# A change to a kernel

A Trainium2 kernel in raw Bass. Each change is traced through the code before it is run; then its result is given, and at the end why.

## The inputs

The reference program's inputs, by name, type and shape:

~~~text
r_dense_features: float32 [512, 128]
ids: int32 [512, 26]
tbl_0: float32 [1000, 128]
tbl_1: float32 [12500, 128]
tbl_2: float32 [1250, 128]
tbl_3: float32 [1000, 128]
tbl_4: float32 [1000, 128]
tbl_5: float32 [1000, 128]
tbl_6: float32 [125000, 128]
tbl_7: float32 [1000, 128]
tbl_8: float32 [1250, 128]
tbl_9: float32 [12500, 128]
tbl_10: float32 [1250, 128]
tbl_11: float32 [1000, 128]
tbl_12: float32 [12500, 128]
tbl_13: float32 [12500, 128]
tbl_14: float32 [12500, 128]
tbl_15: float32 [1000, 128]
tbl_16: float32 [12500, 128]
tbl_17: float32 [1000, 128]
tbl_18: float32 [1000, 128]
tbl_19: float32 [1000, 128]
tbl_20: float32 [12500, 128]
tbl_21: float32 [1000, 128]
tbl_22: float32 [1250, 128]
tbl_23: float32 [1250, 128]
tbl_24: float32 [1250, 128]
tbl_25: float32 [1250, 128]
W_top1: float32 [607, 512]
b_top1: float32 [512]
W_top2: float32 [512, 256]
b_top2: float32 [256]
W_top3: float32 [256, 1]
~~~

## The kernel

This version passes the check below.

~~~python
from contextlib import ExitStack
import concourse.bass as bass
from concourse import mybir
BATCH = 512
FEATURES = 26
DIM = 128
TILE = 128
TILES = BATCH // TILE
HIDDEN1 = 512
HIDDEN2 = 256
SLOT_PITCH = 32
ONEHOT_TABLES = [0, 3, 4, 5, 7]
ONEHOT_ROWS = 1000
SLOTS = FEATURES + 1
GATHERED_TABLES = [f for f in range(FEATURES) if f not in ONEHOT_TABLES]
N_ONEHOT = len(ONEHOT_TABLES)
N_GATHERED = len(GATHERED_TABLES)
DENSE_SLOT = N_ONEHOT
FIRST_GATHERED_SLOT = N_ONEHOT + 1
SLOT_FEATURE = ONEHOT_TABLES + [FEATURES] + GATHERED_TABLES
COLUMNS = SLOTS - 1
PAIR_CHUNKS = -(-COLUMNS // 4)
USED_CHUNKS = [2, 4, 5, 6]
def place_of(f, k):
    if k < 8:
        return 32 * (2 + k // 4) + 8 * (k % 4) + f, PAIR_CHUNKS - 1
    if 12 <= k < 16:
        return 32 * (k % 4) + 16 + f, 2
    return 32 * (k % 4) + f, k // 4
def dlrm_tower(nc, gather_ids, onehot_ids, row_numbers, tables, dense_t, w_pairs, w_dense_a, w_dense_b,
               b1, w2, b2, w3, identity, out):
    F32, I32 = mybir.dt.float32, mybir.dt.int32
    BF16 = mybir.dt.bfloat16
    ALU, ACT = mybir.AluOpType, mybir.ActivationFunctionType
    ROW_CHUNKS = -(-ONEHOT_ROWS // 128)
    LAST_ROWS = ONEHOT_ROWS - 128 * (ROW_CHUNKS - 1)
    PARTS = 3
    BATCH_T = 4
    BATCHES = -(-N_GATHERED // BATCH_T)
    BATCH_SIZE = [min(BATCH_T, N_GATHERED - BATCH_T * b) for b in range(BATCHES)]
    GROUP = 4
    PHASE = 8
    PHASES = TILE // GROUP // PHASE
    CHUNKS1 = HIDDEN1 // 128
    CHUNKS2 = HIDDEN2 // 128
    ctx = ExitStack()
    with ctx:
        def sb(name, shape, dt=F32):
            return ctx.enter_context(nc.sbuf_tensor(name, shape, dt))
        def pb(name, shape):
            return ctx.enter_context(nc.psum_tensor(name, shape, F32))
        def sem(name):
            return ctx.enter_context(nc.semaphore(name))
        gather_idx = sb("gather_idx", [128, TILES, N_GATHERED], I32)
        rows = sb("rows", [128, 2, N_GATHERED, DIM])
        embT = sb("embT", [128, BATCH, SLOT_PITCH])
        pairs = sb("pairs", [128, 2, PAIR_CHUNKS, TILE])
        ident = sb("ident", [128, 128])
        ids_i = sb("ids_i", [128, N_ONEHOT, BATCH], I32)
        row_no = sb("row_no", [128, ROW_CHUNKS])
        table = sb("table", [128, 2, ROW_CHUNKS, DIM])
        rest = sb("rest", [128, 2, ROW_CHUNKS, DIM])
        part = sb("part", [128, 2, PARTS, ROW_CHUNKS, DIM], BF16)
        onehot = sb("onehot", [128, 2, ROW_CHUNKS, BATCH], BF16)
        denseT = sb("denseT", [128, BATCH])
        wp = sb("wp", [128, len(USED_CHUNKS), HIDDEN1])
        wda = sb("wda", [128, HIDDEN1])
        wdb = sb("wdb", [128, HIDDEN1])
        w2s = sb("w2s", [128, CHUNKS1, HIDDEN2])
        w3s = sb("w3s", [128, CHUNKS2])
        b1s = sb("b1s", [128, CHUNKS1])
        b2s = sb("b2s", [128, CHUNKS2])
        h1 = sb("h1", [128, CHUNKS1, TILE])
        h2 = sb("h2", [128, CHUNKS2, TILE])
        y = sb("y", [1, BATCH])
        turned = [pb(f"turned{i}", [128, BATCH_T, TILE]) for i in range(2)]
        dots = [pb(f"dots{i}", [128, PHASE, 128]) for i in range(2)]
        mlp = [pb(f"mlp{i}", [128, 512]) for i in range(2)]
        selected = [dots[i][:, 0:4, :].rearrange("p a b -> p (a b)") for i in range(2)]
        gather_ids_loaded = sem("gather_ids_loaded")
        ident_loaded = sem("ident_loaded")
        row_no_loaded = sem("row_no_loaded")
        onehot_ids_loaded = [sem(f"onehot_ids_loaded{i}") for i in range(N_ONEHOT)]
        table_loaded = [sem(f"table_loaded{i}") for i in range(2)]
        mlp_loaded = sem("mlp_loaded")
        dense_loaded = sem("dense_loaded")
        gathered = [[sem(f"gathered{i}_{b}") for b in range(BATCHES)] for i in range(2)]
        pad_zeroed = sem("pad_zeroed")
        high_ready = sem("high_ready")
        rest_ready = sem("rest_ready")
        mid_ready = sem("mid_ready")
        low_ready = sem("low_ready")
        onehot_ready = sem("onehot_ready")
        table_selected = sem("table_selected")
        table_placed = [sem("table_placed_act"), sem("table_placed_dve")]
        slots_ready = sem("slots_ready")
        weights_added = sem("weights_added")
        transposed = sem("transposed")
        batch_placed = [sem("batch_placed_act"), sem("batch_placed_dve")]
        dots_done = sem("dots_done")
        dots_copied = [sem("dots_copied_act"), sem("dots_copied_dve")]
        folded = sem("folded")
        layer1_done = sem("layer1_done")
        h1_ready = [sem("h1_ready_act"), sem("h1_ready_dve")]
        layer2_done = sem("layer2_done")
        h2_ready = [sem("h2_ready_act"), sem("h2_ready_dve")]
        layer3_done = sem("layer3_done")
        y_ready = sem("y_ready")
        stored = sem("stored")
        PROLOGUE = []
        for i in range(max(N_ONEHOT, BATCHES)):
            if i < N_ONEHOT:
                PROLOGUE.append(("table", 0, i))
            if i < BATCHES:
                PROLOGUE.append(("batch", 0, i))
        STEADY = []
        for t in range(1, TILES):
            p = t - 1
            STEADY += [("dots", p, 0), ("dots", p, 1), ("batch", t, 0), ("dots", p, 2), ("dots", p, 3),
                       ("batch", t, 1), ("layer1", p, 0), ("batch", t, 2), ("layer2", p, 0),
                       ("batch", t, 3), ("layer3", p, 0), ("batch", t, 4), ("batch", t, 5)]
        t = TILES - 1
        EPILOGUE = [("dots", t, i) for i in range(PHASES)] + [("layer1", t, 0), ("layer2", t, 0), ("layer3", t, 0)]
        STEPS = PROLOGUE + STEADY + EPILOGUE
        def batch_no(t, b):
            return t * BATCHES + b
        def placed_by(engine, n):
            return (n + 1 - engine) // 2
        block = ctx.enter_context(nc.Block())
        @block.sync
        def _(sp):
            sp.dma_start(gather_idx[:, :, :], gather_ids).then_inc(gather_ids_loaded, 16)
            full = 128 * (ROW_CHUNKS - 1)
            for i in range(N_ONEHOT):
                if i >= 2:
                    sp.wait_ge(rest_ready, i - 1)
                sp.dma_start(table[:, i % 2, 0:ROW_CHUNKS - 1, :],
                             tables[ONEHOT_TABLES[i]][0:full, :].rearrange("(c p) d -> p c d", p=128)
                             ).then_inc(table_loaded[i % 2], 16)
                if i == 0:
                    sp.wait_ge(pad_zeroed, 1)
                sp.dma_start(table[0:LAST_ROWS, i % 2, ROW_CHUNKS - 1, :],
                             tables[ONEHOT_TABLES[i]][full:ONEHOT_ROWS, :]).then_inc(table_loaded[i % 2], 16)
                if i == 0:
                    sp.dma_start(row_no[:, :], row_numbers).then_inc(row_no_loaded, 16)
                sp.dma_start(ids_i[:, i, :], onehot_ids[i:i + 1, :].broadcast_to([128, BATCH])
                             ).then_inc(onehot_ids_loaded[i], 16)
                if i == 0:
                    sp.dma_start(ident[:, :], identity).then_inc(ident_loaded, 16)
                if i == 1:
                    sp.dma_start(denseT[:, :], dense_t).then_inc(dense_loaded, 16)
            for dst, src in ((wp[:, :, :], w_pairs), (wda[:, :], w_dense_a), (wdb[:, :], w_dense_b),
                             (b1s[:, :], b1), (w2s[:, :, :], w2), (b2s[:, :], b2), (w3s[:, :], w3)):
                sp.dma_start(dst, src).then_inc(mlp_loaded, 16)
            for t in range(TILES):
                for engine in range(2):
                    sp.wait_ge(dots_copied[engine], (t + 1) * PHASES)
                p = pairs[:, t % 2, :, :]
                for k in range(8):
                    to = 32 * (2 + k // 4) + 8 * (k % 4)
                    sp.dma_start(p[to:to + 8, PAIR_CHUNKS - 1, :],
                                 p[32 * (k % 4):32 * (k % 4) + 8, k // 4, :]).then_inc(folded, 16)
                for r in range(4):
                    sp.dma_start(p[32 * r + 16:32 * r + 32, 2, :],
                                 p[32 * r:32 * r + 16, 3, :]).then_inc(folded, 16)
            sp.wait_ge(y_ready, TILES)
            sp.dma_start(out, y[0:1, :]).then_inc(stored, 16)
            sp.wait_ge(stored, 16)
        FOLDS = 12
        MLP_LOADED = 7 * 16
        @block.gpsimd
        def _(pool):
            nc.gpsimd.memset(embT[:, :, SLOTS:SLOT_PITCH], 0.0).then_inc(slots_ready, 1)
            pool.wait_ge(gather_ids_loaded, 16)
            for t in range(TILES):
                for n in range(N_GATHERED):
                    b = n // BATCH_T
                    if t >= 2 and n % BATCH_T == 0:
                        pool.wait_ge(transposed, batch_no(t - 2, b) + 1)
                    pool.indirect_dma_start(
                        out=rows[:, t % 2, n, :], out_offset=None, in_=tables[GATHERED_TABLES[n]][:, :],
                        in_offset=bass.IndirectOffsetOnAxis(ap=gather_idx[:, t, n:n + 1], axis=0),
                    ).then_inc(gathered[t % 2][b], 16)
        def place_table(eng, copy, engine, i):
            eng.wait_ge(table_selected, i + 1)
            copy(embT[:, :, i], selected[i % 2][:, :]).then_inc(table_placed[engine], 1)
        def place_batch(eng, copy, engine, t, b):
            eng.wait_ge(transposed, batch_no(t, b) + 1)
            n, s = BATCH_SIZE[b], FIRST_GATHERED_SLOT + BATCH_T * b
            bank = turned[batch_no(t, b) % 2]
            copy(embT[:, t * TILE:(t + 1) * TILE, s:s + n].rearrange("p b s -> p s b"),
                 bank[:, 0:n, :]).then_inc(batch_placed[engine], 1)
        def copy_dots(eng, copy, engine, t, phase):
            n = t * PHASES + phase
            eng.wait_ge(dots_done, n + 1)
            if t >= 2 and phase == 0:
                eng.wait_ge(layer1_done, t - 1)
            for j in (2 * engine, 2 * engine + 1):
                block_of_j = dots[n % 2][32 * j:32 * j + 32, :, COLUMNS * j:COLUMNS * (j + 1)]
                for r in range(4):
                    c = -(-(COLUMNS - r) // 4)
                    s0 = phase * PHASE * GROUP + j
                    last = copy(
                        pairs[32 * r:32 * r + 32, t % 2, 0:c, s0:s0 + (PHASE - 1) * GROUP + 1:GROUP]
                        .rearrange("p c g -> p g c"),
                        block_of_j[:, :, r::4])
            last.then_inc(dots_copied[engine], 1)
        @block.scalar
        def _(act):
            def copy(dst, src):
                return nc.scalar.copy(dst, src)
            def split_high(i):
                act.wait_ge(table_loaded[i % 2], 32 * (i // 2 + 1))
                if i >= 2:
                    act.wait_ge(table_selected, i - 1)
                nc.scalar.copy(part[:, i % 2, 0, :, :], table[:, i % 2, :, :]).then_inc(high_ready, 1)
            def split_mid(i):
                act.wait_ge(rest_ready, i + 1)
                nc.scalar.copy(part[:, i % 2, 1, :, :], rest[:, i % 2, :, :]).then_inc(mid_ready, 1)
            def step(kind, t, i):
                if kind == "table" and i % 2 == 0:
                    place_table(act, copy, 0, i)
                elif kind == "batch" and batch_no(t, i) % 2 == 0:
                    place_batch(act, copy, 0, t, i)
                elif kind == "dots":
                    copy_dots(act, copy, 0, t, i)
                elif kind == "layer1":
                    if t == 0:
                        act.wait_ge(mlp_loaded, MLP_LOADED)
                    act.wait_ge(layer1_done, t + 1)
                    for m in range(2):
                        last = nc.scalar.activation(h1[:, m, :], mlp[0][:, m * TILE:(m + 1) * TILE], ACT.Relu,
                                                    bias=b1s[:, m:m + 1])
                    last.then_inc(h1_ready[0], 1)
                elif kind == "layer2":
                    act.wait_ge(layer2_done, t + 1)
                    nc.scalar.activation(h2[:, 0, :], mlp[0][:, 0:TILE], ACT.Relu,
                                         bias=b2s[:, 0:1]).then_inc(h2_ready[0], 1)
            split_high(0)
            done = 0
            for i in range(N_ONEHOT):
                if i + 1 < N_ONEHOT:
                    split_high(i + 1)
                split_mid(i)
                if i:
                    step(*PROLOGUE[done])
                    step(*PROLOGUE[done + 1])
                    done += 2
            for s in STEPS[done:]:
                step(*s)
        @block.vector
        def _(dve):
            def copy(dst, src):
                return nc.vector.tensor_copy(dst, src)
            def split_and_onehot(i):
                if i >= 2:
                    dve.wait_ge(table_selected, i - 1)
                dve.wait_ge(onehot_ids_loaded[i], 16)
                for c in range(ROW_CHUNKS):
                    last = nc.vector.tensor_scalar(onehot[:, i % 2, c, :], ids_i[:, i, :], row_no[:, c:c + 1],
                                                   None, ALU.is_equal)
                last.then_inc(onehot_ready, 1)
                dve.wait_ge(high_ready, i + 1)
                nc.vector.tensor_tensor(rest[:, i % 2, :, :], table[:, i % 2, :, :], part[:, i % 2, 0, :, :],
                                        ALU.subtract).then_inc(rest_ready, 1)
                dve.wait_ge(mid_ready, i + 1)
                nc.vector.tensor_tensor(part[:, i % 2, 2, :, :], rest[:, i % 2, :, :], part[:, i % 2, 1, :, :],
                                        ALU.subtract).then_inc(low_ready, 1)
            def step(kind, t, i):
                if kind == "table" and i % 2 == 1:
                    place_table(dve, copy, 1, i)
                elif kind == "batch" and batch_no(t, i) % 2 == 1:
                    place_batch(dve, copy, 1, t, i)
                elif kind == "dots":
                    copy_dots(dve, copy, 1, t, i)
                elif kind == "layer1":
                    dve.wait_ge(layer1_done, t + 1)
                    if t == 0:
                        dve.wait_ge(mlp_loaded, MLP_LOADED)
                    for m in range(2, 4):
                        last = nc.vector.tensor_scalar(h1[:, m, :], mlp[1][:, (m - 2) * TILE:(m - 1) * TILE],
                                                       b1s[:, m:m + 1], 0.0, ALU.add, ALU.max)
                    last.then_inc(h1_ready[1], 1)
                elif kind == "layer2":
                    dve.wait_ge(layer2_done, t + 1)
                    nc.vector.tensor_scalar(h2[:, 1, :], mlp[1][:, 0:TILE], b2s[:, 1:2], 0.0,
                                            ALU.add, ALU.max).then_inc(h2_ready[1], 1)
                elif kind == "layer3":
                    dve.wait_ge(layer3_done, t + 1)
                    nc.vector.tensor_copy(y[0:1, t * TILE:(t + 1) * TILE], mlp[0][0:1, 256:256 + TILE]
                                          ).then_inc(y_ready, 1)
            nc.vector.memset(table[:, :, ROW_CHUNKS - 1, :], 0.0).then_inc(pad_zeroed, 1)
            dve.wait_ge(row_no_loaded, 16)
            split_and_onehot(0)
            dve.wait_ge(dense_loaded, 16)
            nc.vector.tensor_copy(embT[:, :, DENSE_SLOT], denseT[:, :]).then_inc(slots_ready, 1)
            done = 0
            for i in range(1, N_ONEHOT):
                split_and_onehot(i)
                step(*PROLOGUE[done])
                step(*PROLOGUE[done + 1])
                done += 2
            dve.wait_ge(mlp_loaded, MLP_LOADED)
            nc.vector.tensor_tensor(wda[:, :], wda[:, :], wdb[:, :], ALU.add).then_inc(weights_added, 1)
            for s in STEPS[done:]:
                step(*s)
        @block.tensor
        def _(pe):
            def step(kind, t, i):
                if kind == "table":
                    pe.wait_ge(onehot_ready, i + 1)
                    if i >= 2:
                        pe.wait_ge(table_placed[i % 2], i // 2)
                    n = ROW_CHUNKS * PARTS
                    for m in range(n):
                        q, c = divmod(m, ROW_CHUNKS)
                        if c == 0:
                            pe.wait_ge((high_ready, mid_ready, low_ready)[q], i + 1)
                        last = nc.tensor.matmul(selected[i % 2][:, :], part[:, i % 2, q, c, :],
                                                onehot[:, i % 2, c, :], start=(m == 0), stop=(m == n - 1))
                    last.then_inc(table_selected, 1)
                elif kind == "batch":
                    n = batch_no(t, i)
                    if n == 0:
                        pe.wait_ge(ident_loaded, 16)
                    pe.wait_ge(gathered[t % 2][i], 16 * BATCH_SIZE[i] * (t // 2 + 1))
                    if n >= 2:
                        pe.wait_ge(batch_placed[n % 2], n // 2)
                    for m in range(BATCH_SIZE[i]):
                        last = nc.tensor.transpose(turned[n % 2][:, m, :], rows[:, t % 2, BATCH_T * i + m, :],
                                                   ident[:, :])
                    last.then_inc(transposed, 1)
                elif kind == "dots":
                    n = t * PHASES + i
                    if i == 0:
                        for engine in range(2):
                            pe.wait_ge(batch_placed[engine], placed_by(engine, batch_no(t + 1, 0)))
                            pe.wait_ge(table_placed[engine], placed_by(engine, N_ONEHOT))
                        pe.wait_ge(slots_ready, 2)
                    if n >= 2:
                        for engine in range(2):
                            pe.wait_ge(dots_copied[engine], n - 1)
                    for g in range(PHASE):
                        s = t * TILE + (i * PHASE + g) * GROUP
                        last = nc.tensor.matmul(dots[n % 2][:, g, 0:GROUP * COLUMNS], embT[:, s:s + GROUP, :],
                                                embT[:, s:s + GROUP, 1:SLOTS], start=True, stop=True)
                    last.then_inc(dots_done, 1)
                elif kind == "layer1":
                    if t == 0:
                        pe.wait_ge(mlp_loaded, MLP_LOADED)
                        pe.wait_ge(weights_added, 1)
                    if t >= 1:
                        pe.wait_ge(y_ready, t)
                    for m in range(CHUNKS1):
                        dst = mlp[m // 2][:, (m % 2) * TILE:(m % 2 + 1) * TILE]
                        cols = slice(128 * m, 128 * (m + 1))
                        nc.tensor.matmul(dst, wda[:, cols], denseT[:, t * TILE:(t + 1) * TILE],
                                         start=True, stop=False)
                        if m == 0:
                            for engine in range(2):
                                pe.wait_ge(dots_copied[engine], (t + 1) * PHASES)
                            pe.wait_ge(folded, (t + 1) * FOLDS * 16)
                        for u, c in enumerate(USED_CHUNKS):
                            last = nc.tensor.matmul(dst, wp[:, u, cols], pairs[:, t % 2, c, :],
                                                    start=False, stop=(c == USED_CHUNKS[-1]))
                    last.then_inc(layer1_done, 1)
                elif kind == "layer2":
                    for engine in range(2):
                        pe.wait_ge(h1_ready[engine], t + 1)
                    for m in range(CHUNKS2):
                        for c in range(CHUNKS1):
                            last = nc.tensor.matmul(mlp[m][:, 0:TILE], w2s[:, c, 128 * m:128 * (m + 1)],
                                                    h1[:, c, :], start=(c == 0), stop=(c == CHUNKS1 - 1))
                    last.then_inc(layer2_done, 1)
                elif kind == "layer3":
                    for engine in range(2):
                        pe.wait_ge(h2_ready[engine], t + 1)
                    for c in range(CHUNKS2):
                        last = nc.tensor.matmul(mlp[0][0:1, 256:256 + TILE], w3s[:, c:c + 1], h2[:, c, :],
                                                start=(c == 0), stop=(c == CHUNKS2 - 1))
                    last.then_inc(layer3_done, 1)
            for s in STEPS:
                step(*s)
def pair_row(a, b):
    a, b = min(a, b), max(a, b)
    if b == FEATURES:
        return DIM + a
    return DIM + FEATURES + a * (2 * FEATURES - a - 1) // 2 + b - a - 1
def kernel(**inputs):
    import numpy as np
    import concourse.bacc as bacc
    from concourse.bass_utils import run_bass_kernel_spmd
    ids = np.asarray(inputs["ids"])
    w1 = np.asarray(inputs["W_top1"])
    place = np.full((128, len(USED_CHUNKS)), w1.shape[0])
    for k in range(COLUMNS):
        for f in range(k + 1):
            partition, chunk = place_of(f, k)
            place[partition, USED_CHUNKS.index(chunk)] = pair_row(SLOT_FEATURE[f], SLOT_FEATURE[k + 1])
    padded = np.concatenate([w1, np.zeros((1, HIDDEN1), w1.dtype)])
    arrays = {
        "gather_ids": ids[:, GATHERED_TABLES].reshape(TILES, TILE, N_GATHERED).transpose(1, 0, 2),
        "onehot_ids": ids[:, ONEHOT_TABLES].T,
        "row_numbers": np.arange(128)[:, None].astype(np.float32) + 128 * np.arange(-(-ONEHOT_ROWS // 128), dtype=np.float32),
        "dense_t": np.asarray(inputs["r_dense_features"]).T,
        "w_pairs": padded[place],
        "w_dense_a": w1[0:DIM],
        "w_dense_b": w1[w1.shape[0] - DIM:],
        "b1": np.asarray(inputs["b_top1"]).reshape(-1, 128).T,
        "w2": np.asarray(inputs["W_top2"]).reshape(-1, 128, HIDDEN2).transpose(1, 0, 2),
        "b2": np.asarray(inputs["b_top2"]).reshape(-1, 128).T,
        "w3": np.asarray(inputs["W_top3"]).reshape(-1, 128).T,
        "identity": np.eye(128, dtype=np.float32),
    }
    arrays |= {f"tbl_{f}": np.asarray(inputs[f"tbl_{f}"]) for f in range(FEATURES)}
    arrays = {n: np.ascontiguousarray(a) for n, a in arrays.items()}
    nc = bacc.Bacc("TRN2", target_bir_lowering=False, num_devices=1)
    aps = {n: nc.dram_tensor(n, a.shape, mybir.dt.from_np(a.dtype), kind="ExternalInput").ap()
           for n, a in arrays.items()}
    out = nc.dram_tensor("out", (1, BATCH), mybir.dt.float32, kind="ExternalOutput").ap()
    dlrm_tower(nc, aps["gather_ids"], aps["onehot_ids"], aps["row_numbers"],
               [aps[f"tbl_{f}"] for f in range(FEATURES)], aps["dense_t"], aps["w_pairs"], aps["w_dense_a"],
               aps["w_dense_b"], aps["b1"], aps["w2"], aps["b2"], aps["w3"], aps["identity"], out)
    r = run_bass_kernel_spmd(nc, [arrays], core_ids=[0])
    return r.results[0]["out"].reshape(BATCH, 1)
~~~

## The check

Each version is built for the chip and then run in the instruction-level simulator with its race detector on. The run must end, and the outputs must be finite and agree with the reference within bounds. A version can fail by a data race, a semaphore race, a deadlock, NaN or inf, wrong values, a read of memory that it has not written, or a refusal by the build. The simulator fills memory that was never written with NaN and refuses most reads of bytes that still belong to an earlier tile.

## Change 1, to the kernel above

~~~diff
--- before.py
+++ after.py
@@ -30,7 +30,7 @@
 def dlrm_tower(nc, gather_ids, onehot_ids, row_numbers, tables, dense_t, w_pairs, w_dense_a, w_dense_b,
                b1, w2, b2, w3, identity, out):
     F32, I32 = mybir.dt.float32, mybir.dt.int32
-    BF16 = mybir.dt.bfloat16
+    BF16, F16 = mybir.dt.bfloat16, mybir.dt.float16
     ALU, ACT = mybir.AluOpType, mybir.ActivationFunctionType
     ROW_CHUNKS = -(-ONEHOT_ROWS // 128)
     LAST_ROWS = ONEHOT_ROWS - 128 * (ROW_CHUNKS - 1)
@@ -39,8 +39,13 @@
     BATCHES = -(-N_GATHERED // BATCH_T)
     BATCH_SIZE = [min(BATCH_T, N_GATHERED - BATCH_T * b) for b in range(BATCHES)]
     GROUP = 4
-    PHASE = 8
-    PHASES = TILE // GROUP // PHASE
+    GROUPS = TILE // GROUP
+    EARLY = 16
+    DOTS = [(t, 0, COLUMNS, g, 8, 128) for t in range(TILES - 1) for g in range(0, GROUPS, 8)]
+    DOTS += [(TILES - 1, 0, EARLY, g, 16, 64) for g in range(0, GROUPS, 16)]
+    DOTS += [(TILES - 1, EARLY, COLUMNS, g, 16, 64) for g in range(0, GROUPS, 16)]
+    EARLY_BATCHES = -(-(EARLY + 1 - FIRST_GATHERED_SLOT) // BATCH_T)
+    EARLY_SLOTS = FIRST_GATHERED_SLOT + BATCH_T * EARLY_BATCHES
     CHUNKS1 = HIDDEN1 // 128
     CHUNKS2 = HIDDEN2 // 128
     ctx = ExitStack()
@@ -57,6 +62,7 @@
         pairs = sb("pairs", [128, 2, PAIR_CHUNKS, TILE])
         ident = sb("ident", [128, 128])
         ids_i = sb("ids_i", [128, N_ONEHOT, BATCH], I32)
+        ids_h = sb("ids_h", [128, N_ONEHOT, BATCH], F16)
         row_no = sb("row_no", [128, ROW_CHUNKS])
         table = sb("table", [128, 2, ROW_CHUNKS, DIM])
         rest = sb("rest", [128, 2, ROW_CHUNKS, DIM])
@@ -74,9 +80,9 @@
         h2 = sb("h2", [128, CHUNKS2, TILE])
         y = sb("y", [1, BATCH])
         turned = [pb(f"turned{i}", [128, BATCH_T, TILE]) for i in range(2)]
-        dots = [pb(f"dots{i}", [128, PHASE, 128]) for i in range(2)]
+        dots = [pb(f"dots{i}", [128, 1024]) for i in range(2)]
         mlp = [pb(f"mlp{i}", [128, 512]) for i in range(2)]
-        selected = [dots[i][:, 0:4, :].rearrange("p a b -> p (a b)") for i in range(2)]
+        selected = [dots[i][:, 0:512] for i in range(2)]
         gather_ids_loaded = sem("gather_ids_loaded")
         ident_loaded = sem("ident_loaded")
         row_no_loaded = sem("row_no_loaded")
@@ -86,6 +92,7 @@
         dense_loaded = sem("dense_loaded")
         gathered = [[sem(f"gathered{i}_{b}") for b in range(BATCHES)] for i in range(2)]
         pad_zeroed = sem("pad_zeroed")
+        ids_half = sem("ids_half")
         high_ready = sem("high_ready")
         rest_ready = sem("rest_ready")
         mid_ready = sem("mid_ready")
@@ -99,7 +106,7 @@
         batch_placed = [sem("batch_placed_act"), sem("batch_placed_dve")]
         dots_done = sem("dots_done")
         dots_copied = [sem("dots_copied_act"), sem("dots_copied_dve")]
-        folded = sem("folded")
+        folded = [sem(f"folded{i}") for i in range(2)]
         layer1_done = sem("layer1_done")
         h1_ready = [sem("h1_ready_act"), sem("h1_ready_dve")]
         layer2_done = sem("layer2_done")
@@ -113,15 +120,20 @@
                 PROLOGUE.append(("table", 0, i))
             if i < BATCHES:
                 PROLOGUE.append(("batch", 0, i))
-        STEADY = []
-        for t in range(1, TILES):
-            p = t - 1
-            STEADY += [("dots", p, 0), ("dots", p, 1), ("batch", t, 0), ("dots", p, 2), ("dots", p, 3),
-                       ("batch", t, 1), ("layer1", p, 0), ("batch", t, 2), ("layer2", p, 0),
-                       ("batch", t, 3), ("layer3", p, 0), ("batch", t, 4), ("batch", t, 5)]
-        t = TILES - 1
-        EPILOGUE = [("dots", t, i) for i in range(PHASES)] + [("layer1", t, 0), ("layer2", t, 0), ("layer3", t, 0)]
-        STEPS = PROLOGUE + STEADY + EPILOGUE
+        def steps(text):
+            names = {"D": "dots", "B": "batch", "P": "layer1_dense", "L": "layer1", "M": "layer2", "Y": "layer3"}
+            return [(names[w[0]], *map(int, w[1:].split("."))) for w in text.split()]
+        STEPS = PROLOGUE + steps("""
+            D0.0 B1.0 D0.1 B1.1 D0.2 B1.2 D0.3 B1.3 B1.4 B1.5
+            D1.0 D1.1 P0.0 L0.0 B2.0 D1.2 M0.0 D1.3 B2.1 Y0.0 B2.2 B2.3 P1.0 L1.0 B2.4 M1.0 B2.5 Y1.0
+            D2.0 D2.1 B3.0 D2.2 D2.3 B3.1 B3.2 D3.0 D3.1 B3.3 P2.0 L2.0 B3.4 M2.0 Y2.0 P3.0 B3.5
+            D3.2 D3.3 L3.0 M3.0 Y3.0""")
+        def dots_no(t, i):
+            return [n for n, d in enumerate(DOTS) if d[0] == t][i]
+        def folds_after(t):
+            return max(n for n, d in enumerate(DOTS) if d[0] == t and d[1] < EARLY) + 1
+        def dots_after(t):
+            return max(n for n, d in enumerate(DOTS) if d[0] == t) + 1
         def batch_no(t, b):
             return t * BATCHES + b
         def placed_by(engine, n):
@@ -131,7 +143,13 @@
         def _(sp):
             sp.dma_start(gather_idx[:, :, :], gather_ids).then_inc(gather_ids_loaded, 16)
             full = 128 * (ROW_CHUNKS - 1)
+            sp.dma_start(ids_i[:, 0, :], onehot_ids[0:1, :].broadcast_to([128, BATCH])
+                         ).then_inc(onehot_ids_loaded[0], 16)
+            sp.dma_start(row_no[:, :], row_numbers).then_inc(row_no_loaded, 16)
             for i in range(N_ONEHOT):
+                if i >= 1:
+                    sp.dma_start(ids_i[:, i, :], onehot_ids[i:i + 1, :].broadcast_to([128, BATCH])
+                                 ).then_inc(onehot_ids_loaded[i], 16)
                 if i >= 2:
                     sp.wait_ge(rest_ready, i - 1)
                 sp.dma_start(table[:, i % 2, 0:ROW_CHUNKS - 1, :],
@@ -142,10 +160,6 @@
                 sp.dma_start(table[0:LAST_ROWS, i % 2, ROW_CHUNKS - 1, :],
                              tables[ONEHOT_TABLES[i]][full:ONEHOT_ROWS, :]).then_inc(table_loaded[i % 2], 16)
                 if i == 0:
-                    sp.dma_start(row_no[:, :], row_numbers).then_inc(row_no_loaded, 16)
-                sp.dma_start(ids_i[:, i, :], onehot_ids[i:i + 1, :].broadcast_to([128, BATCH])
-                             ).then_inc(onehot_ids_loaded[i], 16)
-                if i == 0:
                     sp.dma_start(ident[:, :], identity).then_inc(ident_loaded, 16)
                 if i == 1:
                     sp.dma_start(denseT[:, :], dense_t).then_inc(dense_loaded, 16)
@@ -154,15 +168,15 @@
                 sp.dma_start(dst, src).then_inc(mlp_loaded, 16)
             for t in range(TILES):
                 for engine in range(2):
-                    sp.wait_ge(dots_copied[engine], (t + 1) * PHASES)
+                    sp.wait_ge(dots_copied[engine], folds_after(t))
                 p = pairs[:, t % 2, :, :]
                 for k in range(8):
                     to = 32 * (2 + k // 4) + 8 * (k % 4)
                     sp.dma_start(p[to:to + 8, PAIR_CHUNKS - 1, :],
-                                 p[32 * (k % 4):32 * (k % 4) + 8, k // 4, :]).then_inc(folded, 16)
+                                 p[32 * (k % 4):32 * (k % 4) + 8, k // 4, :]).then_inc(folded[t % 2], 16)
                 for r in range(4):
                     sp.dma_start(p[32 * r + 16:32 * r + 32, 2, :],
-                                 p[32 * r:32 * r + 16, 3, :]).then_inc(folded, 16)
+                                 p[32 * r:32 * r + 16, 3, :]).then_inc(folded[t % 2], 16)
             sp.wait_ge(y_ready, TILES)
             sp.dma_start(out, y[0:1, :]).then_inc(stored, 16)
             sp.wait_ge(stored, 16)
@@ -190,18 +204,20 @@
             bank = turned[batch_no(t, b) % 2]
             copy(embT[:, t * TILE:(t + 1) * TILE, s:s + n].rearrange("p b s -> p s b"),
                  bank[:, 0:n, :]).then_inc(batch_placed[engine], 1)
-        def copy_dots(eng, copy, engine, t, phase):
-            n = t * PHASES + phase
+        def copy_dots(eng, copy, engine, t, i):
+            n = dots_no(t, i)
+            _, k0, k1, g0, groups, pitch = DOTS[n]
             eng.wait_ge(dots_done, n + 1)
-            if t >= 2 and phase == 0:
+            if t >= 2 and i == 0:
                 eng.wait_ge(layer1_done, t - 1)
+            bank = dots[n % 2][:, 0:groups * pitch].rearrange("p (g x) -> p g x", x=pitch)
             for j in (2 * engine, 2 * engine + 1):
-                block_of_j = dots[n % 2][32 * j:32 * j + 32, :, COLUMNS * j:COLUMNS * (j + 1)]
+                block_of_j = bank[32 * j:32 * j + 32, :, (k1 - k0) * j:(k1 - k0) * (j + 1)]
                 for r in range(4):
-                    c = -(-(COLUMNS - r) // 4)
-                    s0 = phase * PHASE * GROUP + j
+                    c0, c1 = k0 // 4, -(-(k1 - r) // 4)
+                    s0 = g0 * GROUP + j
                     last = copy(
-                        pairs[32 * r:32 * r + 32, t % 2, 0:c, s0:s0 + (PHASE - 1) * GROUP + 1:GROUP]
+                        pairs[32 * r:32 * r + 32, t % 2, c0:c1, s0:s0 + (groups - 1) * GROUP + 1:GROUP]
                         .rearrange("p c g -> p g c"),
                         block_of_j[:, :, r::4])
             last.then_inc(dots_copied[engine], 1)
@@ -209,6 +225,9 @@
         def _(act):
             def copy(dst, src):
                 return nc.scalar.copy(dst, src)
+            def halve_ids(i):
+                act.wait_ge(onehot_ids_loaded[i], 16)
+                nc.scalar.copy(ids_h[:, i, :], ids_i[:, i, :]).then_inc(ids_half, 1)
             def split_high(i):
                 act.wait_ge(table_loaded[i % 2], 32 * (i // 2 + 1))
                 if i >= 2:
@@ -236,10 +255,12 @@
                     act.wait_ge(layer2_done, t + 1)
                     nc.scalar.activation(h2[:, 0, :], mlp[0][:, 0:TILE], ACT.Relu,
                                          bias=b2s[:, 0:1]).then_inc(h2_ready[0], 1)
+            halve_ids(0)
             split_high(0)
             done = 0
             for i in range(N_ONEHOT):
                 if i + 1 < N_ONEHOT:
+                    halve_ids(i + 1)
                     split_high(i + 1)
                 split_mid(i)
                 if i:
@@ -255,9 +276,9 @@
             def split_and_onehot(i):
                 if i >= 2:
                     dve.wait_ge(table_selected, i - 1)
-                dve.wait_ge(onehot_ids_loaded[i], 16)
+                dve.wait_ge(ids_half, i + 1)
                 for c in range(ROW_CHUNKS):
-                    last = nc.vector.tensor_scalar(onehot[:, i % 2, c, :], ids_i[:, i, :], row_no[:, c:c + 1],
+                    last = nc.vector.tensor_scalar(onehot[:, i % 2, c, :], ids_h[:, i, :], row_no[:, c:c + 1],
                                                    None, ALU.is_equal)
                 last.then_inc(onehot_ready, 1)
                 dve.wait_ge(high_ready, i + 1)
@@ -300,12 +321,17 @@
                 step(*PROLOGUE[done])
                 step(*PROLOGUE[done + 1])
                 done += 2
+            nc.vector.memset(embT[:, (TILES - 1) * TILE:, EARLY_SLOTS:SLOTS], 0.0).then_inc(slots_ready, 1)
             dve.wait_ge(mlp_loaded, MLP_LOADED)
             nc.vector.tensor_tensor(wda[:, :], wda[:, :], wdb[:, :], ALU.add).then_inc(weights_added, 1)
             for s in STEPS[done:]:
                 step(*s)
         @block.tensor
         def _(pe):
+            def cols(m):
+                return slice(128 * m, 128 * (m + 1))
+            def hidden(m):
+                return mlp[m // 2][:, (m % 2) * TILE:(m % 2 + 1) * TILE]
             def step(kind, t, i):
                 if kind == "table":
                     pe.wait_ge(onehot_ready, i + 1)
@@ -331,38 +357,47 @@
                                                    ident[:, :])
                     last.then_inc(transposed, 1)
                 elif kind == "dots":
-                    n = t * PHASES + i
-                    if i == 0:
+                    n = dots_no(t, i)
+                    _, k0, k1, g0, groups, pitch = DOTS[n]
+                    batches = EARLY_BATCHES if k1 == EARLY else BATCHES
+                    for engine in range(2):
+                        pe.wait_ge(batch_placed[engine], placed_by(engine, batch_no(t, batches)))
+                    if n == 0:
                         for engine in range(2):
-                            pe.wait_ge(batch_placed[engine], placed_by(engine, batch_no(t + 1, 0)))
                             pe.wait_ge(table_placed[engine], placed_by(engine, N_ONEHOT))
-                        pe.wait_ge(slots_ready, 2)
+                        pe.wait_ge(slots_ready, 3)
                     if n >= 2:
                         for engine in range(2):
                             pe.wait_ge(dots_copied[engine], n - 1)
-                    for g in range(PHASE):
-                        s = t * TILE + (i * PHASE + g) * GROUP
-                        last = nc.tensor.matmul(dots[n % 2][:, g, 0:GROUP * COLUMNS], embT[:, s:s + GROUP, :],
-                                                embT[:, s:s + GROUP, 1:SLOTS], start=True, stop=True)
+                    width = GROUP * (k1 - k0)
+                    for g in range(groups):
+                        s = t * TILE + (g0 + g) * GROUP
+                        last = nc.tensor.matmul(dots[n % 2][:, g * pitch:g * pitch + width],
+                                                embT[:, s:s + GROUP, :], embT[:, s:s + GROUP, 1 + k0:1 + k1],
+                                                start=True, stop=True)
                     last.then_inc(dots_done, 1)
-                elif kind == "layer1":
+                elif kind == "layer1_dense":
                     if t == 0:
                         pe.wait_ge(mlp_loaded, MLP_LOADED)
                         pe.wait_ge(weights_added, 1)
                     if t >= 1:
                         pe.wait_ge(y_ready, t)
                     for m in range(CHUNKS1):
-                        dst = mlp[m // 2][:, (m % 2) * TILE:(m % 2 + 1) * TILE]
-                        cols = slice(128 * m, 128 * (m + 1))
-                        nc.tensor.matmul(dst, wda[:, cols], denseT[:, t * TILE:(t + 1) * TILE],
-                                         start=True, stop=False)
-                        if m == 0:
-                            for engine in range(2):
-                                pe.wait_ge(dots_copied[engine], (t + 1) * PHASES)
-                            pe.wait_ge(folded, (t + 1) * FOLDS * 16)
+                        nc.tensor.matmul(hidden(m), wda[:, cols(m)], denseT[:, t * TILE:(t + 1) * TILE],
+                                         start=(m % 2 == 0), stop=False, skip_group_check=True)
+                    pe.wait_ge(folded[t % 2], (t // 2 + 1) * FOLDS * 16)
+                    for m in range(CHUNKS1):
+                        nc.tensor.matmul(hidden(m), wp[:, 0, cols(m)], pairs[:, t % 2, USED_CHUNKS[0], :],
+                                         start=False, stop=False, skip_group_check=True)
+                elif kind == "layer1":
+                    for engine in range(2):
+                        pe.wait_ge(dots_copied[engine], dots_after(t))
+                    for m in range(CHUNKS1):
                         for u, c in enumerate(USED_CHUNKS):
-                            last = nc.tensor.matmul(dst, wp[:, u, cols], pairs[:, t % 2, c, :],
-                                                    start=False, stop=(c == USED_CHUNKS[-1]))
+                            if u:
+                                last = nc.tensor.matmul(hidden(m), wp[:, u, cols(m)], pairs[:, t % 2, c, :],
+                                                        start=False, stop=(c == USED_CHUNKS[-1]),
+                                                        skip_group_check=True)
                     last.then_inc(layer1_done, 1)
                 elif kind == "layer2":
                     for engine in range(2):
~~~

### Trace

1. Hunks in the diff's order.
 - F16 is added. PHASE and PHASES give way to `DOTS`, `EARLY`, `EARLY_BATCHES` and `EARLY_SLOTS`.
 - `ids_h` [128, 5, 512] fp16 is new. `dots` becomes flat [128, 1024], and `selected` its first 512 columns.
 - `ids_half` is new, and `folded` becomes two semaphores.
 - The step list is written out, with the helpers `dots_no`, `folds_after` and `dots_after`.
 - SP loads ids and row numbers earlier. Folds wait on `folds_after(t)`.
 - `copy_dots` takes a column range and a pitch.
 - ACT gains `halve_ids`. DVE compares `ids_h` and gains a memset of embT for the last tile.
 - PE dots get ranged waits. Layer 1 splits into `layer1_dense` and `layer1`, with `start=(m % 2 == 0)`.

2. Constants. COLUMNS = 26, PAIR_CHUNKS = 7, BATCHES = 6 with sizes 4,4,4,4,4,1. `EARLY_BATCHES` = ceil((17-6)/4) = 3 and `EARLY_SLOTS` = 18. DOTS numbers 0..11 cover tiles 0..2; 12 and 13 are tile 3 columns 0..15; 14 and 15 are tile 3 columns 16..25. `folds_after` gives 4, 8, 12, 14 and `dots_after` gives 4, 8, 12, 16. The D words in the text appear in numerical order, and so do the B words, so the cumulative counters keep their meaning.

3. Space and bank shapes. Growth is 5120 bytes per partition. The SBUF total is about 179,088 bytes, far below 208 KiB. PSUM stays at 2+2, 4+4, 2+2 KiB. A full matmul writes 104 columns at pitch 128, an early one 64 at pitch 64, and a late one 40 at pitch 64. Since 512 is a multiple of both pitches, none crosses a 2 KiB bank. `selected` ends at column 512, exactly one bank.

4. `ids_h`. `halve_ids(i)` waits for `onehot_ids_loaded[i]` and increments `ids_half`; DVE waits `ids_half >= i + 1`. Are the values exact? Ids stay below 1000 and fp16 holds integers to 2048, so equality against fp32 `row_no` is unharmed. The int32 read is from SBUF and converts through fp32. `row_no` is awaited once by DVE before the first compare. Could ACT block here? SP issues `ids_i[i]` before its `rest_ready` wait, so `halve_ids(2)` needs nothing from later ACT work. `split_high(2)` still needs `table_selected >= 1`, which needs `mid_ready >= 1`, already issued by `split_mid(0)`. No cycle.

5. `copy_dots` shapes. Full: r = 0..3 gives chunks 7,7,6,6 against 26 columns strided by 4, lengths 7,7,6,6. Early: c0 = 0 and c1 = 4 for all r, lengths 4. Late: c0 = 4, c1 = 7,7,6,6, and 10 columns strided give 3,3,2,2. For g0 = 16, j = 3, the slice starts at 67 and its last index is 127. Shapes match. ACT reads quadrants 0 and 1, DVE 2 and 3, so the shared bank does not collide by the Trainium skill's page on PSUM, which permits different quadrants together.

6. Do folds of tile 3 race the late copies? Folds run after `dots_copied >= 14`. They read chunks 0, 1 and 3 and write chunk 2 rows 32r+16..32r+31 and chunk 6 partitions 64..127. Late copies write chunks 4 and 5 everywhere and chunk 6 only for r = 0, 1, partitions 0..63. The bytes are disjoint. All sources lie in early columns.

7. Early dots read all 32 slots of tile 3 as the stationary operand. Slots 18..26 have no gathered data yet; who writes them? `nc.vector.memset(embT[:, (TILES - 1) * TILE:, EARLY_SLOTS:SLOTS], 0.0)` does, and dots 0 waits `slots_ready >= 3`, the total of Pool memset, dense copy and this memset. Slots 6..17 need batches (3,0..2): `batch_no(3,3)` = 21 gives ACT 11 and DVE 10, the numbers of even and odd batches below 21. Could batch (3,3), writing slots 18..21, land during D3.0 or D3.1? Its copy waits for `transposed`, incremented by a transpose issued after D3.1. The Trainium skill's TensorE page states matmuls start and complete in program order, so those reads are over. The memset precedes these copies through `slots_ready` and the same PE queue. Late dots wait for 24 batches, 12 each, so their f rows up to 25 are real. Early columns only use f <= 15, so the zero slots never reach a weighted row.

8. PSUM accumulation in layer 1. For mlp[0], m = 0 uses start, which clears bits over the whole bank by the Trainium skill's PSUM page, then m = 1 with start False at columns 128:256 finds clear bits and overwrites. m = 2 and 3 do likewise in mlp[1]. No other start reaches these banks before `layer1`: between P3.0 and L3.0 stand B3.5, D3.2 and D3.3, which use `turned` and `dots`. The other P/L pairs are adjacent. Previous readers: layer 1 and 2 readers precede layer 3 through `h1_ready` and `h2_ready`, and `y_ready >= t` guards the last read of mlp[0]. Each Y(t-1) is listed before P(t).

9. P reads chunk 2 after only `folded[t % 2] >= (t // 2 + 1) * 192`. Are the engine copies of chunk 2 ordered? SP issued those DMAs after waiting on both `dots_copied` counters, so twelve complete DMAs imply the copies. L then waits `dots_after(t)` for chunks 4, 5 and 6. The thresholds are 192, 192, 384, 384.

10. Can other increments meet those waits? Folds of tile 2 need the tile 2 copies, which begin after `layer1_done >= 1`, hence after P0's wait on `folded[0]`. Folds of tile 3 need `layer1_done >= 2`, after P1's wait on `folded[1]`. While P2 waits on `folded[0]`, tile 3 folds may already run, but on `folded[1]`. The split closes exactly that mixing. The same `layer1_done` guards protect the pairs buffers against overwrite.

11. Deadlock trace. ACT and DVE walk the same STEPS and have no handler for `layer1_dense`. D0.0 needs the memset, which DVE issues before its `mlp_loaded` wait. P0.0 needs D0.3 copied, P1.0 needs D1.3, P2.0 needs D2.3 and P3.0 needs D3.1; each is earlier. D2.0's copy needs L0.0 and D3.0's needs L1.0, both earlier. D1.0, D2.0, D3.0 and D3.2 have their batches listed before them: 12, 18, 21 and 24. Gathers for tiles 2 and 3 wait on transposes of tiles 0 and 1, also earlier. Every wait points backward.

12. Reuse of `dots` needs `dots_copied >= n - 1` for n >= 2; n = 0 waits 3 and 2 table placements before overwriting `selected`, and n = 1 follows on the PE queue. h1 is rewritten only after the next `layer1_done`, later than the previous layer 2 on PE; h2 is rewritten after the next layer 2, past the previous layer 3. No use of PHASE or PHASES remains in the changed places.

13. Weighing: nothing found leads to a failure. The riskiest new access is the early dots' read of slots 18..26 of the last tile, closed by the memset with `slots_ready` at 3 and by B3.3 standing after D3.1. Next is the start-less m = 1 group, closed by the bank-wide clear of m = 0. The forecast is that it passes.

Verdict before the run: it passes the check (chance of passing: 89 in 100).

### Result

The version passed the check.

## Why change 1 passed

A near version failed with a semaphore race:

~~~text
SemaphoreRace: SP (I-126) increments semaphore 142:folded from 576 to 592 and is not ordered after PE (I-1454)'s wait for it >= 576, which can be met by SP (I-112) (incremented it to 400), SP (I-113) (incremented it to 416), SP (I-114) (incremented it to 432), SP (I-115) (incremented it to 448), SP (I-116) (incremented it to 464), SP (I-117) (incremented it to 480), SP (I-118) (incremented it to 496), SP (I-119) (incremented it to 512), SP (I-120) (incremented it to 528), SP (I-121) (incremented it to 544), SP (I-122) (incremented it to 560), SP (I-123) (incremented it to 576) and also by SP (I-113) (incremented it to 416), SP (I-114) (incremented it to 432), SP (I-115) (incremented it to 44 [cut]
~~~

From that version to this one:

~~~diff
--- before.py
+++ after.py
@@ -107,5 +107,5 @@
         dots_done = sem("dots_done")
         dots_copied = [sem("dots_copied_act"), sem("dots_copied_dve")]
-        folded = sem("folded")
+        folded = [sem(f"folded{i}") for i in range(2)]
         layer1_done = sem("layer1_done")
         h1_ready = [sem("h1_ready_act"), sem("h1_ready_dve")]
@@ -127,5 +127,5 @@
             D0.0 B1.0 D0.1 B1.1 D0.2 B1.2 D0.3 B1.3 B1.4 B1.5
             D1.0 D1.1 P0.0 L0.0 B2.0 D1.2 M0.0 D1.3 B2.1 Y0.0 B2.2 B2.3 P1.0 L1.0 B2.4 M1.0 B2.5 Y1.0
-            D2.0 D2.1 B3.0 D2.2 D2.3 B3.1 B3.2 D3.0 D3.1 B3.3 P2.0 L2.0 B3.4 M2.0 P3.0 Y2.0 B3.5
+            D2.0 D2.1 B3.0 D2.2 D2.3 B3.1 B3.2 D3.0 D3.1 B3.3 P2.0 L2.0 B3.4 M2.0 Y2.0 P3.0 B3.5
             D3.2 D3.3 L3.0 M3.0 Y3.0""")
         def dots_no(t, i):
@@ -174,8 +174,8 @@
                     to = 32 * (2 + k // 4) + 8 * (k % 4)
                     sp.dma_start(p[to:to + 8, PAIR_CHUNKS - 1, :],
-                                 p[32 * (k % 4):32 * (k % 4) + 8, k // 4, :]).then_inc(folded, 16)
+                                 p[32 * (k % 4):32 * (k % 4) + 8, k // 4, :]).then_inc(folded[t % 2], 16)
                 for r in range(4):
                     sp.dma_start(p[32 * r + 16:32 * r + 32, 2, :],
-                                 p[32 * r:32 * r + 16, 3, :]).then_inc(folded, 16)
+                                 p[32 * r:32 * r + 16, 3, :]).then_inc(folded[t % 2], 16)
             sp.wait_ge(y_ready, TILES)
             sp.dma_start(out, y[0:1, :]).then_inc(stored, 16)
@@ -386,5 +386,5 @@
                         nc.tensor.matmul(hidden(m), wda[:, cols(m)], denseT[:, t * TILE:(t + 1) * TILE],
                                          start=(m % 2 == 0), stop=False, skip_group_check=True)
-                    pe.wait_ge(folded, (t + 1) * FOLDS * 16)
+                    pe.wait_ge(folded[t % 2], (t // 2 + 1) * FOLDS * 16)
                     for m in range(CHUNKS1):
                         nc.tensor.matmul(hidden(m), wp[:, 0, cols(m)], pairs[:, t % 2, USED_CHUNKS[0], :],
~~~

The riskiest place is PE's wait for the folds in `layer1_dense`, because P2.0 now stands after D3.0 and D3.1 in the step list. SP may issue the folds of tile 3 once `dots_copied` reaches `folds_after(3)` = 14, and those copies need only `layer1_done` at 2, so P2.0 does not hold them back.

With one `folded`, P2.0 waited for 3 × 12 × 16 = 576. The message shows SP (I-126) raising the semaphore from 576 to 592, not ordered after that wait; by the code it is not ordered after the folds of tile 2 either, since SP does not wait for them. 592 is the first fold of tile 3. A wait that such increments can also meet does not prove that the folds of tile 2 have landed.

The line that keeps it right is `pe.wait_ge(folded[t % 2], (t // 2 + 1) * FOLDS * 16)` with `then_inc(folded[t % 2], 16)`. Tiles 0 and 2 share `folded[0]`, and tile 2's copies wait for `layer1_done >= 1`, which follows P0.0. Tiles 1 and 3 share `folded[1]`, and tile 3's copies wait for `layer1_done >= 2`, which follows P1.0.

The step list differs too. The near version put P3.0 before Y2.0, though P3.0 waits for `y_ready >= 3`, which needs Y2.0 on the same PE queue. By the code that would hang; the message shows only the race (the hang was not run).

On a chip. No chip run of this version is shown, and a pass in the simulator leaves that open.

The trace in hindsight. The forecast was right. Step 10 decided it: it asked whether tile 3 folds can run while P2.0 waits, and closed this with the two semaphores and the `layer1_done` guards of 1 and 2. Step 8 noted that each Y(t-1) precedes P(t), the order that the near version broke at P3.0.

Recounted and found to hold: 179,088 bytes of SBUF, batch counts 12, 18, 21 and 24, placements 11 and 10, fold thresholds 192, 192, 384, 384, and copy lengths 7,7,6,6 and 3,3,2,2.

The pass settles, for the checker, the early read of slots 18..26, the group without its own start at m = 1, and the disjoint folds and late copies of tile 3. Step 4 takes the ids as below 1000 from `ONEHOT_ROWS`.

To carry over. When a reordered step list lets the DMAs of a later tile be issued while a consumer still waits on an earlier tile's count, check whether both increment one semaphore, and whether each reuse of it is ordered after the previous wait or after the increments which that wait counts. For every moved step, check also that what its waits need stands earlier on the same queue.
